# A change to a kernel

A Trainium2 kernel in raw Bass. Each change is traced through the code before it is run; then its result is given, and at the end why.

## The inputs

The reference program's inputs, by name, type and shape:

~~~text
x: float32 [3125, 64]
src: int32 [53125]
dst: int32 [53125]
edge_attr_8: float32 [53125, 8]
L0_gnn_Wq: float32 [64, 64]
L0_gnn_bq: float32 [64]
L0_gnn_Wk: float32 [64, 64]
L0_gnn_bk: float32 [64]
L0_gnn_Wv: float32 [64, 64]
L0_gnn_bv: float32 [64]
L0_gnn_Wo: float32 [64, 64]
L0_gnn_bo: float32 [64]
L1_gnn_W_P_w: float32 [64, 128]
L1_gnn_W_P_b: float32 [128]
L1_gnn_W_pos: float32 [1, 128]
L1_gnn_qT: float32 [2, 128, 128]
L1_gnn_kT: float32 [2, 128, 128]
L1_gnn_vT: float32 [2, 128, 128]
L1_gnn_ln_scale: float32 [2, 128]
L1_gnn_ln_bias: float32 [2, 128]
L1_gnn_inv_w: float32 [128, 64]
L1_gnn_inv_b: float32 [64]
~~~

## The kernel

This version passes the check below. Parts that the changes do not touch are left out, as marked.

~~~python
from contextlib import ExitStack
import concourse.bass as bass
from concourse import mybir
P = 128
N = 3125
E = 53125
D0, H0 = 64, 8
DM, H1 = 128, 4
LAYERS = 2
NB = -(-N // P)
NPAD = NB * P
TG = 4
SLOTS = 4
RING = 10
HI = 32
W0P = 2 + H0
VW0 = D0 + H0
PB = 512 // VW0
BIG = 1.0e38
CB = 4
EC = -(-E // P)
TAIL = E - (EC - 1) * P
EG = 4
# ... lines 24 to 29 stand in the diff
FAR = -1000
EARLY, BESIDE, BETWEEN = 104, 0, 8
PC = EC // 4
C = -(-NB // CB)
OWN = [(c, range(c * CB, min(c * CB + CB, NB))) for c in range(C)]
# ... lines 35 to 41 stand in the diff
    ALU = mybir.AluOpType
    ACT = mybir.ActivationFunctionType
    AX = mybir.AxisListType
    ds = bass.ds
    ctx = ExitStack()
    with ctx:
        def sb(name, shape, dt=f32):
            return ctx.enter_context(nc.sbuf_tensor(name, shape, dt))
        def dram(name, shape, dt=f32):
            return nc.dram_tensor(name, shape, dt, kind="Internal").ap()
        def sem(name):
            return ctx.enter_context(nc.semaphore(name))
        def sems(name, n):
            return [sem(f"{name}{k}") for k in range(n)]
        sorted_d = dram("sorted_d", [P * T, W0P])
        grouped_d = dram("grouped_d", [P * T, 2], i32)
        segT0_d = dram("segT0_d", [T, P], bf16)
        segT1_d = dram("segT1_d", [T, P], bf16)
        kv0_d = dram("kv0_d", [NPAD, 2 * D0])
        kv1_d = [dram(f"kv1_{l}_d", [NPAD, 2 * DM]) for l in range(LAYERS)]
        ident = sb("ident", [P, P])
        ident16 = sb("ident16", [P, P], f16)
        ones_below = sb("ones_below", [P, 2 * P])
        ones, below = ones_below[:, 0:P], ones_below[:, P:2 * P]
        above = sb("above", [P, P])
        after = sb("after", [P, P])
        iota = sb("iota", [P, P])
        iota16 = sb("iota16", [P, P], f16)
        ones16 = sb("ones16", [P, P], f16)
        node = sb("node", [P, 1])
        S0 = sb("S0", [P, T, W0P])
        rows0 = sb("rows0", [P, EC], i32)
        gate0 = sb("gate0", [P, T + 1])
        blk_bc = gate0[:, 0:T]
        seg0 = sb("seg0", [P, T])
        tiles = sb("tiles", [P, T], i32)
        blk0, off0, blk1 = tiles[0:1, :], tiles[32:33, :], tiles[64:65, :]
        span0 = sb("span0", [1, HI], i32)
        pay1 = sb("pay1", [P, EC, 2], i32)
        rows1 = sb("rows1", [P, EC], i32)
        S1 = sb("S1", [P, T, 2], i32)
        seg1 = gate0[:, 0:T]
        arena = sb("arena", [P, T * D0 + 256])
        work = sb("work", [P, 5632])
        def taker(tensor, taken):
            at = [taken]
            def take(*shape, dt=f32):
                size = 1
                for n in shape:
                    size *= n
                words = size if dt in (f32, i32) else -(-size // 2)
                ap = tensor[:, at[0]:at[0] + words]
                at[0] += words
                if dt is not f32:
                    ap = ap.bitcast(dt)[:, 0:size]
                if len(shape) == 2:
                    ap = ap.rearrange("p (a b) -> p a b", a=shape[0])
                if len(shape) == 3:
                    ap = ap.rearrange("p (a b c) -> p a b c", a=shape[0], b=shape[1])
                return ap
            return take
        take = taker(arena, 18944)
        src1, dst1 = take(EC, dt=i32), take(EC, dt=i32)
# ... lines 105 to 117 stand in the diff
        lane_i = take(QUAD * EG, dt=i32)
        cnt, incl, seed = take(P)[0:HI], take(P)[0:HI], take(P)[0:HI]
        look = take(4)[0:HI]
        look16 = take(2, dt=f16)[0:HI]
        per_lane = take(QUAD * EG)
        tiles_i = take(2, dt=i32)[0:HI, 0:1]
        tiles_f, ends0 = (take(1)[0:HI] for _ in range(2))
        ge0 = take(T)[0:HI]
        iota_t = take(T)[0:HI]
        step0 = take(3, T)[32:33]
        attr = work[:, P:P + EC * H0].rearrange("p (a b) -> p a b", a=EC)
        kvst = attr.rearrange("p a b -> p (a b)")[:, 0:NB * 2 * D0].rearrange("p (a b) -> p a b", a=NB)
        take = taker(arena, 0)
        A1 = take(NB, EC, dt=f16)
        M1 = take(NB, PC)
        hs_early = A1.rearrange("p a b -> p (a b)").bitcast(f32)[:, 0:NB * D0].rearrange("p (a b) -> p a b", a=NB)
        sq_early = A1.rearrange("p a b -> p (a b)").bitcast(f32)[:, NB * D0:2 * NB * D0].rearrange("p (a b) -> p a b", a=NB)
        ones1 = take(EC)
        place_f = take(EC)
        blk_i, place1, hi1, lo1 = (take(EC, dt=i32) for _ in range(4))
        blk_f = take(EC, dt=f16)
# ... lines 139 to 144 stand in the diff
        emb = take(NB, DM)
        res = take(NB, DM)
        embT = take(2, CB * P)
        dev = take(2, CB, DM)
        qkv = take(NB, 3 * DM)
        hs, sq = take(NB, D0), take(NB, D0)
        more_kv = [take(TG, 2 * DM) for _ in range(RING - SLOTS)]
        diff = work[:, 0:P]
        take = taker(work, 0)
        RT = take(2, TG * P)
        segb = take(4, BC * P, dt=bf16)
        prod = take(2, TG, DM)
        vw = take(3, TG, DM)
        take = taker(work, 2 * TG * P)
        bwd = take(H0 + 1, T + 2)
        take = taker(work, 2 * TG * P + 4 * BC * P // 2 + 2 * TG * DM)
        vw0 = take(2, TG, VW0)
        xs = sb("xs", [P, NB, D0])
        mean = sb("mean", [P, NB])
        var = sb("var", [P, NB])
        W0 = sb("W0", [D0 + 1, 3 * D0])
        Wo = sb("Wo", [D0 + 1, D0])
        Wp = sb("Wp", [D0 + 2, DM])
        W1 = sb("W1", [P, LAYERS, 3, DM])
        lns = sb("lns", [P, LAYERS])
        lnb = sb("lnb", [P, LAYERS])
        lns_bc = sb("lns_bc", [P, DM])
        lnb_bc = sb("lnb_bc", [P, DM])
        invw = sb("invw", [P, D0])
        invb = sb("invb", [P, D0])
        eps = sb("eps", [P, 1])
        kv = sb("kv", [P, SLOTS, TG, 2 * DM])
        ring = [kv[:, n, :, :] for n in range(SLOTS)] + more_kv
# ... lines 178 to 182 left out
        q0 = chunks[:, 0:NB * D0].rearrange("p (a b) -> p a b", a=NB)
        take = taker(chunks, 0)
        chunk_f, chunk_b = take(H0 + 1, NB), take(H0 + 1, NB)
        meets, whole = take(NB), take(NB)
        meets_h, whole_h = take(H0, NB), take(H0, NB)
        CH = NB * H0 // 2
        carry = take(2, 2, P)[0:CH]
        link = take(2, P)[0:CH]
        lines = work[0:CH, 0:8 * P].rearrange("p (k a e) -> p k a e", k=4, a=2)
        red = sb("red", [P, 2, TG * H0])
        wts = sb("wts", [P, 3, TG, H1])
        rden = sb("rden", [P, NB, H0])
        PS = ctx.enter_context(nc.psum_tensor("PS", [P, 8 * 512], f32))
        banks = [PS[:, n * 512:(n + 1) * 512] for n in range(8)]
        s_turn = sem("s_turn")
        s_const = sem("s_const")
        s_mask = sem("s_mask")
        s_tail = sem("s_tail")
        s_ends = sem("s_ends")
        s_attr = sem("s_attr")
        s_v = sem("s_v")
        s_key = sem("s_key")
        s_oh = sem("s_oh")
        s_ohu = sem("s_ohu")
        s_scan = sem("s_scan")
        s_tiles = sem("s_tiles")
        s_starts = sem("s_starts")
        s_seed = sem("s_seed")
        s_look0 = sem("s_look0")
        s_ge0 = sem("s_ge0")
        s_blk0 = sem("s_blk0")
        s_span = sem("s_span")
        s_at = sem("s_at")
        s_ats = sem("s_ats")
        s_diag = sem("s_diag")
        s_bc = sem("s_bc")
        s_rank = sem("s_rank")
        s_look = sem("s_look")
        s_first = sem("s_first")
        s_h = sem("s_h")
        s_hs = sem("s_hs")
        s_more = sem("s_more")
        s_row = sem("s_row")
        s_pay = sem("s_pay")
        s_paya = sem("s_paya")
        s_sc0 = sem("s_sc0")
        s_pat = sem("s_pat")
        s_fill = sem("s_fill")
        s_S = sem("s_S")
        s_seg0 = sem("s_seg0")
        s_tot1 = sem("s_tot1")
        s_cnt1 = sem("s_cnt1")
        s_scan1 = sem("s_scan1")
        s_place1 = sem("s_place1")
        s_ge1 = sem("s_ge1")
        s_blk1 = sem("s_blk1")
        s_row1 = sem("s_row1")
        s_sc1 = sem("s_sc1")
        s_x = sem("s_x")
        s_w = sem("s_w")
        s_zero = sem("s_zero")
        s_var = sem("s_var")
        s_std = sem("s_std")
        s_hn = sem("s_hn")
        s_tp = sem("s_tp")
        s_ts = sem("s_ts")
        s_pj = sem("s_pj")
        s_pjs = sem("s_pjs")
        s_tab0 = sem("s_tab0")
        s_t0 = sem("s_t0")
        s_t0s = sem("s_t0s")
# ... lines 254 to 284 left out
        s_en = sem("s_en")
        s_emb = sem("s_emb")
        s_pq = sem("s_pq")
        s_qkv = sem("s_qkv")
        s_tab1 = sem("s_tab1")
        s_clear = sem("s_clear")
        s_dist1 = sem("s_dist1")
        s_R1 = sem("s_R1")
        s_RT1 = sem("s_RT1")
        s_qe1 = sem("s_qe1")
        s_prod1 = sem("s_prod1")
        s_red1 = sem("s_red1")
        s_clip1 = sem("s_clip1")
        s_exp1 = sem("s_exp1")
        s_vw1 = sem("s_vw1")
        s_sum1 = sem("s_sum1")
        s_num = sem("s_num")
        s_var1 = sem("s_var1")
        s_std1 = sem("s_std1")
        s_y = sem("s_y")
        s_yT = sem("s_yT")
        s_fin = sem("s_fin")
        s_add = sem("s_add")
        s_kv0 = sems("s_kv0_", SLOTS)
        s_kv1 = sems("s_kv1_", RING)
        s_segb0 = sems("s_segb0_", 4)
        s_segb1 = sems("s_segb1_", 4)
        vcount = [0]
        def vstep(ins):
            vcount[0] += 1
            ins.then_inc(s_v, 1)
            nc.vector.wait_ge(s_v, vcount[0])
# ... lines 317 to 326 stand in the diff
        SPAN = banks[6][0:1, 0:HI]
        COUNTS, BEFORE = banks[7][:, 0:NB], banks[7][:, 32:32 + NB]
        BLOCKS1 = banks[7][:, 0:T]
        def loads_sync(sp):
            most = (EC - 1) * P
            sp.wait_ge(s_tail, 1)
            for to, at in ((src1, src), (dst1, dst)):
                sp.dma_start(to[:, 0:EC - 1], at[0:most].rearrange("(p t) -> p t", p=P)).then_inc(s_ends, 16)
                sp.dma_start(to[0:TAIL, EC - 1:EC], at[most:E].rearrange("(p t) -> p t", t=1)
                             ).then_inc(s_ends, 16)
            load_x(sp)
            sp.dma_start(attr[:, 0:EC - 1, :], edge_attr[0:most].rearrange("(p t) h -> p t h", p=P)
                         ).then_inc(s_attr, 16)
            sp.dma_start(attr[0:TAIL, EC - 1, :], edge_attr[most:E]).then_inc(s_attr, 16)
            load_weights(sp)
            sp.wait_ge(s_pat, 1)
            sp.dma_start(sorted_d.rearrange("(p t) w -> p t w", p=P), S0[:, :, :]).then_inc(s_fill, 16)
            sp.dma_start(grouped_d.rearrange("(p t) w -> p t w", p=P), S1[:, :, :]).then_inc(s_fill, 16)
        def sorted_sync(sp):
            sp.wait_ge(s_sc0, 16 * EC)
            sp.wait_ge(s_tab0, 16 * C)
            sp.dma_start(S0[:, :, :], sorted_d.rearrange("(p t) w -> p t w", p=P)).then_inc(s_S, 16)
        iota_h = iota16[:, 0:HI].unsqueeze(1).to_broadcast([P, EG, HI])
        def onehots(g, b):
            cols = slice(g * EG, g * EG + EG)
            nc.vector.tensor_tensor(A16[:, b, :, :], iota_h, khi[:, cols].unsqueeze(2).to_broadcast([P, EG, HI]),
                                    ALU.is_equal)
            for j in range(EG):
                done = nc.vector.tensor_scalar(B16[:, b, j, :], iota16[:, :], klo[:, g * EG + j:g * EG + j + 1],
                                               None, ALU.is_equal)
            done.then_inc(s_oh, 1)
        def keys_vector(dve):
            dve.wait_ge(s_ends, 64)
            vstep(nc.vector.tensor_scalar(digit_i, dst1, 7, None, ALU.logical_shift_right))
            vstep(nc.vector.tensor_copy(khi, digit_i))
            vstep(nc.vector.tensor_scalar(digit_i, dst1, P - 1, None, ALU.bitwise_and))
            vstep(nc.vector.tensor_copy(klo, digit_i))
            nc.vector.tensor_scalar(keyc, dst1, -2048.0, None, ALU.add).then_inc(s_key, 1)
            dve.wait_ge(s_key, 1)
            dve.wait_ge(s_fill, 32)
            nc.vector.tensor_scalar(S0[:, 0:EC, 0:1], dst1.unsqueeze(2), 1.0, None, ALU.add)
# ... lines 368 to 383 stand in the diff
            nc.vector.tensor_copy(look16[:, 1:2], STARTS)
            vstep(nc.vector.tensor_copy(look[:, 1:2], STARTS))
            nc.vector.tensor_tensor(ends0, look[:, 1:2], tiles_f, ALU.add).then_inc(s_look0, 1)
            dve.wait_ge(s_look0, 1)
# ... lines 388 to 410 stand in the diff
                        group_step(dve, 1 + n // (2 * NB + 1), n % (2 * NB + 1))
                if s == QUAD - 1:
                    rows_vector(dve, q)
        def rows_vector(dve, q):
            more = MORE[q % 2]
            dve.wait_ge(s_first, (q + 1) * QUAD * EG)
            dve.wait_ge(s_more, q + 1)
            vstep(nc.vector.tensor_tensor(place, rank.rearrange("p a b -> p (a b)"),
                                          first.rearrange("p a b -> p (a b)"), ALU.add))
            vstep(nc.vector.reciprocal(per_lane, more[:, :, 0]))
            vstep(nc.vector.scalar_tensor_tensor(ratio, place, 0.5, per_lane, ALU.add, ALU.mult))
            vstep(nc.vector.tensor_copy(lane_i, ratio))
            vstep(nc.vector.tensor_copy(lane, lane_i))
            vstep(nc.vector.tensor_tensor(over, lane, ratio, ALU.is_gt))
            vstep(nc.vector.tensor_tensor(lane, lane, over, ALU.subtract))
            vstep(nc.vector.scalar_tensor_tensor(over, lane, 1.0, more[:, :, 0], ALU.mult, ALU.mult))
            vstep(nc.vector.scalar_tensor_tensor(lane, lane, float(T), over, ALU.mult, ALU.subtract))
            vstep(nc.vector.tensor_tensor(lane, lane, more[:, :, 1], ALU.add))
            nc.vector.tensor_tensor(rows0[:, q * QUAD * EG:(q + 1) * QUAD * EG], lane, place,
                                    ALU.add).then_inc(s_row, 1)
            dve.wait_ge(s_row, q + 1)
        def tables0_vector(dve):
            dve.wait_ge(s_blk0, 1)
            vstep(nc.vector.tensor_scalar(blk_bc, BLOCKS0, float(NB - 1), None, ALU.min))
            nc.vector.tensor_copy(blk0, blk_bc[0:1, :])
            for k in range(3):
                done = nc.vector.tensor_scalar(step0[:, k, :], blk_bc[32:33, :], float(PB * (k + 1)), float(512 - PB * VW0),
                                               ALU.is_ge, ALU.mult)
            vstep(done)
            vstep(nc.vector.tensor_tensor(step0[:, 0, :], step0[:, 0, :], step0[:, 1, :], ALU.add))
            vstep(nc.vector.tensor_tensor(step0[:, 0, :], step0[:, 0, :], step0[:, 2, :], ALU.add))
            vstep(nc.vector.scalar_tensor_tensor(off0, blk_bc[32:33, :], float(VW0), step0[:, 0, :], ALU.mult,
                                                 ALU.add))
# ... lines 444 to 501 stand in the diff
            act.wait_ge(s_attr, 32)
            act.wait_ge(s_fill, 32)
            nc.scalar.copy(S0[:, 0:EC - 1, 2:W0P], attr[:, 0:EC - 1, :])
            nc.scalar.copy(S0[0:TAIL, EC - 1, 2:W0P], attr[0:TAIL, EC - 1, :]).then_inc(s_paya, 1)
            act.wait_ge(s_paya, 1)
# ... lines 507 to 537 stand in the diff
                n = P if c < EC - 1 else TAIL
                gp.indirect_dma_start(
                    out=sorted_d, out_offset=bass.IndirectOffsetOnAxis(ap=rows0[0:n, c:c + 1], axis=0),
                    in_=S0[0:n, c, :], in_offset=None).then_inc(s_sc0, 16)
        def scatter1_gpsimd(gp, columns):
            for t in columns:
                n = P if t < EC - 1 else TAIL
                if t % PC == 0:
                    gp.wait_ge(s_row1, t // PC + 1)
                gp.indirect_dma_start(
                    out=grouped_d, out_offset=bass.IndirectOffsetOnAxis(ap=rows1[0:n, t:t + 1], axis=0),
                    in_=pay1[0:n, t, :], in_offset=None).then_inc(s_sc1, 16)
        def scatters_gpsimd(gp):
            gp.wait_ge(s_fill, 32)
            scatter1_gpsimd(gp, range(EARLY))
            gp.wait_ge(s_pay, 1)
            gp.wait_ge(s_paya, 1)
            at = EARLY
            for q in range(NQ):
                scatter0_gpsimd(gp, q)
                scatter1_gpsimd(gp, range(at, at + BESIDE))
                at += BESIDE
            scatter1_gpsimd(gp, range(at, at + BETWEEN))
        def group_vector(dve):
            vstep(nc.vector.tensor_scalar(blk_i, src1, 7, None, ALU.logical_shift_right))
            vstep(nc.vector.tensor_copy(blk_f, blk_i))
            nc.vector.tensor_scalar(pay1[:, :, 0:1], src1.unsqueeze(2), P - 1, None, ALU.bitwise_and)
            nc.vector.tensor_copy(pay1[:, :, 1:2], dst1.unsqueeze(2))
            nc.vector.memset(ones1, 1.0)
            for b in range(NB):
                done = nc.vector.tensor_scalar(A1[:, b, :], blk_f, float(b), None, ALU.is_equal, ALU.add,
                                               accum_out=tot1[:, b:b + 1])
            done.then_inc(s_tot1, 1)
# ... lines 571 to 574 left out
            vstep(nc.vector.tensor_tensor_scan(end1, ones[:, 0:NB], cnt1, 0.0, ALU.mult, ALU.add))
            vstep(nc.vector.tensor_tensor(base1, end1, cnt1, ALU.subtract))
            vstep(nc.vector.scalar_tensor_tensor(base1, base1, float(P), BEFORE, ALU.mult, ALU.add))
            vstep(nc.vector.tensor_scalar(base1, base1, -1.0, None, ALU.add))
            vstep(nc.vector.scalar_tensor_tensor(sel1, end1[0:NB, :], 1.0, ident[0:NB, 0:NB], ALU.mult,
                                                 ALU.mult, accum_out=endp1))
# ... lines 581 to 585 left out
        def group_step(dve, k, n):
            cols = slice(k * PC, (k + 1) * PC)
            if n < NB:
                if n == 0:
                    since(dve, s_row1, k)
                    if k == 0:
                        dve.wait_ge(s_tot1, 1)
                nc.vector.tensor_tensor_scan(M1[:, n, :], ones1[:, cols], A1[:, n, cols], base1[:, n:n + 1],
                                             ALU.mult, ALU.add).then_inc(s_scan1, 1)
            elif n < 2 * NB:
                b = n - NB
                if b == 0:
                    dve.wait_ge(s_scan1, (k + 1) * NB)
                    vstep(nc.vector.tensor_copy(base1, M1[:, :, PC - 1]))
                nc.vector.tensor_tensor(M1[:, b, :], M1[:, b, :], A1[:, b, cols], ALU.mult).then_inc(s_place1, 1)
            else:
# ... lines 602 to 606 left out
                nc.vector.scalar_tensor_tensor(rows1[:, cols], lo1[:, cols], float(T), hi1[:, cols], ALU.mult,
# ... lines 608 to 620 left out
        def constants_gpsimd(gp):
            kw = dict(allow_small_or_imprecise_dtypes=True)
            nc.gpsimd.memset(src1[:, EC - 1:EC], NPAD)
            nc.gpsimd.memset(dst1[:, EC - 1:EC], NPAD).then_inc(s_tail, 1)
# ... lines 625 to 634 left out
        def constants_vector(dve):
            nc.vector.memset(ones, 1.0)
            nc.vector.memset(ones16[:, :], 1.0)
            nc.vector.memset(zeros16, 0.0)
            dve.wait_ge(s_const, 1)
            nc.vector.tensor_scalar(ident[:, :], diff, 0.0, None, ALU.is_equal)
            nc.vector.tensor_scalar(ident16[:, :], diff, 0.0, None, ALU.is_equal)
            nc.vector.tensor_scalar(below[:, :], diff, 0.0, None, ALU.is_lt)
            nc.vector.tensor_scalar(after[:, :], diff, 1.0, None, ALU.is_equal)
            nc.vector.tensor_scalar(node[:, :], diff[:, 0:1], -1.0, None, ALU.mult)
# ... lines 645 to 675 left out
        def norm_vector(dve, n, dev_h, dev_sq):
# ... lines 677 to 679 left out
            vstep(nc.vector.tensor_scalar(mean[:, :], mean[:, :], 1.0 / D0, None, ALU.mult))
            vstep(nc.vector.tensor_tensor(dev_h, xs[:, :, :],
                                          mean[:, :].unsqueeze(2).to_broadcast([P, NB, D0]), ALU.subtract))
            vstep(nc.vector.tensor_tensor(dev_sq, dev_h, dev_h, ALU.mult))
            vstep(nc.vector.tensor_reduce(var[:, :], dev_sq, AX.X, ALU.add))
            nc.vector.tensor_scalar(var[:, :], var[:, :], 1.0 / D0, 1e-5, ALU.mult, ALU.add).then_inc(s_var, 1)
            dve.wait_ge(s_std, n + 1)
            vstep(nc.vector.reciprocal(var[:, :], var[:, :]))
            vstep(nc.vector.tensor_tensor(dev_h, dev_h,
                                          var[:, :].unsqueeze(2).to_broadcast([P, NB, D0]), ALU.mult))
# ... lines 690 to 693 left out
        def turned_scalar(act, n):
            for c, own in OWN:
                act.wait_ge(s_tp, n * C + c + 1)
                nc.scalar.copy(hT[0:D0, c * CB * P:(own[-1] + 1) * P],
                               banks[c][0:D0, 0:len(own) * P]).then_inc(s_ts, 1)
        def turned_tensor(pe, n, rows_h):
            pe.wait_ge(s_hn, n + 1)
            for c, own in OWN:
                for b in own:
                    done = nc.tensor.transpose(banks[c][0:D0, (b % CB) * P:(b % CB + 1) * P], rows_h[:, b, :],
                                               ident[:, :])
                done.then_inc(s_tp, 1)
            pe.wait_ge(s_ts, (n + 1) * C)
        def project0_tensor(pe):
            pe.wait_ge(s_w, wcount[0])
            for b in range(NB):
                since(pe, s_pjs, b - 3)
                nc.tensor.matmul(banks[b % 4][:, 0:3 * D0], hT[0:D0 + 1, b * P:(b + 1) * P], W0[:, :], start=True,
                                 stop=True).then_inc(s_pj, 1)
        def project0_scalar(act):
            for b in range(NB):
                act.wait_ge(s_pj, b + 1)
                nc.scalar.copy(q0[:, b, :], banks[b % 4][:, 0:D0])
                nc.scalar.copy(kvst[:, b, :], banks[b % 4][:, D0:3 * D0]).then_inc(s_pjs, 1)
# ... lines 718 to 722 left out
        def gather0_gpsimd(gp):
            gp.wait_ge(s_tab0, 16 * C)
            gp.wait_ge(s_S, 16)
            for g in range(NG):
                since(gp, s_prod0, g - SLOTS + 1)
                since(gp, s_vc, g - SLOTS + 1)
# ... lines 729 to 734 left out
        def seg0_vector(dve):
# ... lines 736 to 742 left out
            nc.vector.tensor_scalar(gate0[:, 1:T], gate0[:, 1:T], 2 * BIG, -BIG, ALU.mult, ALU.add).then_inc(s_gate, 1)
            dve.wait_ge(s_t0, 1)
            nc.vector.tensor_copy(segT, banks[7][0:T // 4, :].rearrange("p (a e) -> p a e", a=4)).then_inc(s_t0s, 1)
        def seg_tensor(pe, seg, ready, turned):
            pe.wait_ge(ready, 1)
            n = T // 4
            for a in range(4):
                done = nc.tensor.transpose(banks[7][0:n, a * P:(a + 1) * P], seg[:, a * n:(a + 1) * n],
                                           ident[:, :])
# ... lines 752 to 756 left out
        def spread0_sync(sp):
            for u in range(T // BC):
                since(sp, s_RT0, (u - 3) * (BC // TG))
                sp.dma_start(segb[:, u % 4, :], segT0_d[u * BC:(u + 1) * BC, :].rearrange("t e -> (t e)")
                             .partition_broadcast(P)).then_inc(s_segb0[u % 4], 16)
        def a_vector(dve):
            def one_hot_t(g):
                u = g // (BC // TG)
                dve.wait_ge(s_segb0[u % 4], 16 * (u // 4 + 1))
                since(dve, s_qe0, g - 1)
                at = (g % (BC // TG)) * TG * P
                nc.vector.tensor_scalar(RT[:, g % 2, :], segb[:, u % 4, at:at + TG * P], node[:, 0:1], None,
# ... lines 769 to 772 left out
            for g in range(NG):
# ... lines 774 to 777 left out
                since(dve, s_red0, g - 1)
                nc.vector.tensor_tensor(prod[:, g % 2, :, 0:D0], kv[:, g % SLOTS, :, 0:D0],
                                        banks[g % 2][:, 0:TG * D0].rearrange("p (j c) -> p j c", j=TG),
                                        ALU.mult).then_inc(s_prod0, 1)
                dve.wait_ge(s_prod0, g + 1)
                since(dve, s_lg0, g - 1)
# ... lines 784 to 787 left out
                at = S0[:, g * TG:(g + 1) * TG, 2:W0P]
                nc.vector.scalar_tensor_tensor(
                    at, red[:, g % 2, :].rearrange("p (j h) -> p j h", j=TG), (D0 // H0) ** -0.5, at,
                    ALU.mult, ALU.add).then_inc(s_lg0, 1)
        def load_tensor(table, g, most):
            _, got = nc.values_load_multi_w_load_instructions(
                table[:, g * TG:(g + 1) * TG], min_val=0, max_val=most, engines=[mybir.EngineType.PE])
            return got
        def a_tensor(pe):
            table = q0[:, :, :].rearrange("p b c -> p (b c)")
            for g in range(NG):
                blocks = load_tensor(blk0, g, NB - 1)
                pe.wait_ge(s_RT0, g + 1)
                since(pe, s_prod0, g - 1)
                for j in range(TG):
                    done = nc.tensor.matmul(banks[g % 2][:, j * D0:(j + 1) * D0], RT[:, g % 2, j * P:(j + 1) * P],
                                            table[:, ds(blocks[j] * D0, D0)], start=True, stop=True)
                done.then_inc(s_qe0, 1)
        def a_scalar(act):
            for g in range(NG):
                act.wait_ge(s_kv0[g % SLOTS], 16 * TG * (g // SLOTS + 1))
                nc.scalar.copy(values[:, g * TG:(g + 1) * TG, :], kv[:, g % SLOTS, :, D0:2 * D0]).then_inc(s_vc, 1)
# ... lines 810 to 822 left out
        def max_vector(dve):
# ... lines 824 to 841 left out
            vstep(nc.vector.tensor_scalar(whole, whole, 2 * BIG, -BIG, ALU.mult, ALU.add))
# ... lines 843 to 845 left out
            vstep(nc.vector.tensor_scalar(meets, meets, 2 * BIG, -BIG, ALU.mult, ALU.add))
# ... lines 847 to 867 left out
            for b in range(NB):
                at = fwd[:, 0:H0, ds(places0[b] + 1, 1)]
                vstep(nc.vector.tensor_tensor(at, at, into[:, 0, :, b:b + 1], ALU.max))
                at = bwd[:, 0:H0, ds(places0[b + 1], 1)]
                vstep(nc.vector.tensor_tensor(at, at, into[:, 1, :, b:b + 1], ALU.max))
# ... lines 873 to 876 left out
        def max_tensor(pe):
# ... lines 878 to 880 left out
            def turn(bank, pair):
                for n, rows_h in enumerate(pair):
                    flat = rows_h[:, 0:H0, :].rearrange("p h b -> p (h b)")
                    for k in range(2):
                        done = nc.tensor.transpose(bank[0:CH, (n * 2 + k) * P:(n * 2 + k + 1) * P],
                                                   flat[:, k * CH:(k + 1) * CH], ident[:, :])
# ... lines 887 to 891 left out
            for k in range(2):
                for a in range(2):
                    done = nc.tensor.transpose(banks[5][:, (k * 2 + a) * CH:(k * 2 + a + 1) * CH], carry[:, k, a, :],
                                               ident[0:CH, 0:CH])
            done.then_inc(s_carries, 1)
        def max_scalar(act):
            for n in range(2):
                act.wait_ge(s_turn, n + 1)
                nc.scalar.copy(lines[:, 2 * n:2 * n + 2, :, :],
# ... lines 901 to 903 left out
            at = S0[:, :, 2:W0P]
            nc.scalar.activation(at, at, ACT.Exp).then_inc(s_ex, 1)
            act.wait_ge(s_ex, 1)
        def b_vector(dve):
            dve.wait_ge(s_ex, 1)
            for g in range(NG):
                since(dve, s_sum0, g - SLOTS + 1)
# ... lines 911 to 915 left out
                since(dve, s_sum0, g - 1)
                nc.vector.tensor_tensor(
# ... lines 918 to 920 left out
                    ALU.mult).then_inc(s_vw0, 1)
        def b_scalar(act):
            for g in range(NG):
                since(act, s_sum0, g - 1)
                nc.scalar.copy(vw0[:, g % 2, :, D0:VW0], S0[:, g * TG:(g + 1) * TG, 2:W0P]).then_inc(s_wb, 1)
        def b_tensor(pe):
            pe.wait_ge(s_clear0, 1)
            for g in range(NG):
# ... lines 929 to 932 left out
                for j in range(TG):
                    done = nc.tensor.matmul(PS[:, ds(places[j], VW0)], R[:, g % SLOTS, j, :], vw0[:, g % 2, j, :],
                                            start=False, stop=True, skip_group_check=True)
# ... lines 936 to 938 left out
        def out0_vector(dve):
# ... lines 940 to 946 left out
            for sums, lo, hi in PARTS:
                done = nc.vector.tensor_tensor(
                    hs[:, lo:hi, :].rearrange("p b (h d) -> p b h d", h=H0),
                    sums[:, :, 0:D0].rearrange("p b (h d) -> p b h d", h=H0),
                    rden[:, lo:hi, :].unsqueeze(3).to_broadcast([P, hi - lo, H0, D0 // H0]), ALU.mult)
# ... lines 952 to 969 left out
        def seg1_sync(sp):
            sp.wait_ge(s_sc1, 16 * EC)
# ... lines 972 to 989 left out
        def embed_tensor(pe):
            for c, own in OWN:
                w = len(own) * P
                lo = c * CB * P
                since(pe, s_eTs, c - 1)
                nc.tensor.matmul(banks[c % 2][:, 0:w], Wp[:, :], hT[:, lo:lo + w], start=True,
                                 stop=True).then_inc(s_eT, 1)
                since(pe, s_en, c - 1)
# ... lines 998 to 1002 left out
        def project1_tensor(pe, l, c, own):
            pe.wait_ge(s_eTs, l * C + c + 1)
            for b in own:
                n = l * NB + b
                since(pe, s_qkv, n - 1)
# ... lines 1008 to 1011 left out
        def project1_scalar(act, l, c, own):
            for b in own:
                n = l * NB + b
                act.wait_ge(s_pq, n + 1)
                nc.scalar.copy(qkv[:, b, :], banks[6 + n % 2][:, 0:3 * DM]).then_inc(s_qkv, 1)
        def embed_scalar(act):
            for c, own in OWN:
# ... lines 1019 to 1022 left out
                nc.scalar.copy(embT[:, c % 2, 0:w], banks[c % 2][:, 0:w]).then_inc(s_eTs, 1)
# ... lines 1024 to 1039 left out
        def gather1_gpsimd(gp, l):
# ... lines 1041 to 1043 left out
            for g in range(NG):
                n = l * NG + g
                s = n % RING
                since(gp, s_vw1, n - RING + 1)
# ... lines 1048 to 1052 left out
        def c_vector(dve, l):
            def one_hot_t(g):
# ... lines 1055 to 1058 left out
                since(dve, s_qe1, n - 1)
                at = (g % (BC // TG)) * TG * P
                nc.vector.tensor_scalar(RT[:, g % 2, :], segb[:, (n // (BC // TG)) % 4, at:at + TG * P],
                                        node[:, 0:1], None, ALU.is_equal).then_inc(s_RT1, 1)
            def logits(g):
# ... lines 1064 to 1067 left out
                nc.vector.tensor_tensor(prod[:, g % 2, :, :], ring[s][:, :, 0:DM],
                                        banks[7].rearrange("p (j c) -> p j c", j=TG),
                                        ALU.mult).then_inc(s_prod1, 1)
                dve.wait_ge(s_prod1, n + 1)
                since(dve, s_exp1, n - 1)
# ... lines 1073 to 1078 left out
            def weigh(g):
# ... lines 1080 to 1082 left out
                since(dve, s_sum1, n - 2)
                nc.vector.tensor_tensor(
# ... lines 1085 to 1087 left out
                    ALU.mult).then_inc(s_vw1, 1)
# ... lines 1089 to 1096 left out
        def c_scalar(act, l):
            def one_hot(g):
                n = l * NG + g
                s = n % SLOTS
                since(act, s_sum1, n - SLOTS + 1)
# ... lines 1102 to 1112 left out
            for g in range(NG):
# ... lines 1114 to 1117 left out
                since(act, s_sum1, n - 2)
                nc.scalar.activation(wts[:, n % 3, :, :].rearrange("p j h -> p (j h)"),
                                     red[:, g % 2, 0:TG * H1], ACT.Exp).then_inc(s_exp1, 1)
        def c_tensor(pe, l):
# ... lines 1122 to 1126 left out
            def expand(g):
                n = l * NG + g
                pe.wait_ge(s_RT1, n + 1)
                since(pe, s_prod1, n)
                table = qkv.rearrange("p b c -> p (b c)")
                for j in range(TG):
                    done = nc.tensor.matmul(banks[7][:, j * DM:(j + 1) * DM], RT[:, g % 2, j * P:(j + 1) * P],
                                            table[:, ds(blocks[g % 3][j] * (3 * DM), DM)], start=True, stop=True)
                done.then_inc(s_qe1, 1)
            def sums(g):
# ... lines 1137 to 1140 left out
                for j in range(TG):
                    nc.tensor.matmul(PS[:, ds(blocks[g % 3][j] * DM, DM)], R[:, s, j, :], vw[:, n % 3, j, :],
                                     start=False, stop=True, skip_group_check=True)
                    done = nc.tensor.matmul(PS[:, ds(blocks[g % 3][j] * H1 + NB * DM, H1)], R[:, s, j, :],
                                            wts[:, n % 3, j, :], start=False, stop=True, skip_group_check=True)
# ... lines 1146 to 1155 left out
        def post_vector(dve, l):
            last = l == LAYERS - 1
            def residual(i, c, own):
                lo, hi = own[0], own[-1] + 1
                nc.vector.tensor_tensor(
# ... lines 1161 to 1163 left out
                    ALU.mult).then_inc(s_num, 1)
# ... lines 1165 to 1167 left out
                vstep(nc.vector.tensor_scalar(mean[:, lo:hi], mean[:, lo:hi], 1.0 / DM, None, ALU.mult))
# ... lines 1169 to 1171 left out
                vstep(nc.vector.tensor_tensor(dev[:, i % 2, 0:hi - lo, :], res[:, lo:hi, :], res[:, lo:hi, :],
                                              ALU.mult))
                nc.vector.tensor_reduce(var[:, lo:hi], dev[:, i % 2, 0:hi - lo, :], AX.X,
                                        ALU.add).then_inc(s_var1, 1)
            def norm(i, c, own):
# ... lines 1177 to 1179 left out
                nc.vector.tensor_tensor(res[:, lo:hi, :], res[:, lo:hi, :],
                                        var[:, lo:hi].unsqueeze(2).to_broadcast([P, hi - lo, DM]),
                                        ALU.mult).then_inc(s_y, 1)
# ... lines 1183 to 1195 left out
            if not last:
                for c, own in OWN:
# ... lines 1198 to 1200 left out
                    vstep(nc.vector.tensor_tensor(emb[:, lo:hi, :], res[:, lo:hi, :],
                                                  lns_bc[:, :].unsqueeze(1).to_broadcast(to), ALU.mult))
                    vstep(nc.vector.tensor_tensor(emb[:, lo:hi, :], emb[:, lo:hi, :],
                                                  lnb_bc[:, :].unsqueeze(1).to_broadcast(to), ALU.add))
        def post_scalar(act, l):
# ... lines 1206 to 1210 left out
            def features(i, c, own):
# ... lines 1212 to 1221 left out
                if l < LAYERS - 1:
                    before = sum(len(FIRST[m][1]) for m in range(i))
                    for m, b in enumerate(own):
                        n = (l + 1) * NB + before + m
                        act.wait_ge(s_pq, n + 1)
                        nc.scalar.copy(qkv[:, b, :], banks[6 + n % 2][:, 0:3 * DM]).then_inc(s_qkv, 1)
# ... lines 1228 to 1232 left out
        def post_tensor(pe, l):
            for i, (c, own) in enumerate(FIRST):
                pe.wait_ge(s_y, l * C + i + 1)
                pe.wait_ge(s_num, l * C + i + 1)
                for b in own:
                    done = nc.tensor.transpose(banks[c][:, (b % CB) * P:(b % CB + 1) * P], res[:, b, :],
                                               ident[:, :])
                done.then_inc(s_yT, 1)
                pe.wait_ge(s_eTs, (l + 1) * C + i + 1)
                if l < LAYERS - 1:
                    before = sum(len(FIRST[m][1]) for m in range(i))
                    for m, b in enumerate(own):
                        n = (l + 1) * NB + before + m
                        since(pe, s_qkv, n - 1)
# ... lines 1247 to 1250 left out
                else:
                    since(pe, s_add, i - 1)
# ... lines 1253 to 1281 left out
        def _(gp):
# ... lines 1283 to 1285 left out
            scatter1_gpsimd(gp, range(EARLY + NQ * BESIDE + BETWEEN, EC))
# ... lines 1287 to 1372 left out
~~~

## The check

Each version is built for the chip and then run in the instruction-level simulator with its race detector on. The run must end, and the outputs must be finite and agree with the reference within bounds. A version can fail by a data race, a semaphore race, a deadlock, NaN or inf, wrong values, a read of memory that it has not written, or a refusal by the build. The simulator fills memory that was never written with NaN and refuses most reads of bytes that still belong to an earlier tile.

## Change 1, to the kernel above

~~~diff
--- before.py
+++ after.py
@@ -24,6 +24,8 @@
 NEG = EC // EG
 QUAD = 4
 NQ = NEG // QUAD
+ONES = 16
+AHEAD = 4
 T = 440
 NG = T // TG
 BC = 8
@@ -35,7 +37,7 @@
 FIRST = [OWN[C - 1]] + OWN[:C - 1]
 assert NB % CB == 1 and N % P and EC % (EG * QUAD) == 0 and NPAD - N < P
 assert T * P + P > E + NB * (P - 1) and T % BC == 0 and BC % TG == 0
-assert EC % 4 == 0 and EARLY <= PC and EARLY + NQ * BESIDE + BETWEEN < EC
+assert EC % 4 == 0 and NEG % AHEAD == 0 and ONES % AHEAD == 0 and EARLY <= PC and EARLY + NQ * BESIDE + BETWEEN < EC
 def build(nc, x, src, dst, edge_attr, wq, bq, wk, bk, wv, bv, wo, bo, wp, wpb, wpos, qT, kT, vT,
           ln_scale, ln_bias, inv_w, inv_b, out):
     f32, i32, f16, bf16 = mybir.dt.float32, mybir.dt.int32, mybir.dt.float16, mybir.dt.bfloat16
@@ -105,13 +107,9 @@
         digit_i = take(EC, dt=i32)
         khi = take(EC, dt=f16)
         klo, keyc = take(EC), take(EC)
-        A16 = take(2, EG, HI, dt=f16)
-        B16 = take(2, EG, P, dt=f16)
-        AT = take(2, EG, P)[0:HI]
-        AT16 = take(2, EG, P, dt=f16)[0:HI]
-        diag = take(2 * EG, P, dt=f16)
+        diag = take(4 * EG, P, dt=f16)
         zeros16 = take(P, dt=f16)
-        Hs = take(2, P)[0:HI]
+        Hs = take(4, P)[0:HI]
         scr, scr2 = take(2, 2 * P), take(2, P)
         rank, first = take(QUAD, EG), take(QUAD, EG)
         place, ratio, lane, over = (take(QUAD * EG) for _ in range(4))
@@ -139,6 +137,10 @@
         tot1, cnt1, end1, base1, ge1 = take(NB), take(NB), take(NB), take(NB), take(T)[0:NB]
         cnt1_i = take(NB, dt=i32)
         sel1, endp1 = take(NB)[0:NB], take(2)[0:NB, 0:1]
+        A16 = take(ONES, EG * HI, dt=f16).rearrange("p g (j e) -> p g j e", j=EG)
+        B16 = take(ONES, EG * P, dt=f16).rearrange("p g (j e) -> p g j e", j=EG)
+        AT = take(3, EG, P)[0:HI]
+        AT16 = take(3, EG, P, dt=f16)[0:HI]
         values = arena[:, 0:T * D0].rearrange("p (t c) -> p t c", c=D0)
         segT = arena[:, T * D0:T * D0 + 256].bitcast(bf16).rearrange("p (a e) -> p a e", a=4)[0:T // 4]
         take = taker(arena, 0)
@@ -317,10 +319,11 @@
         def since(eng, semaphore, value):
             if value > 0:
                 eng.wait_ge(semaphore, value)
-        H = banks[0][0:HI, 0:P]
-        KEYS = [banks[2 + n][:, 0:2 * P] for n in range(2)]
-        LOOK = [banks[4 + n][:, 0:2 * P] for n in range(2)]
-        ATP = banks[6].bitcast(f16)[0:HI, 0:EG * P].rearrange("p (j e) -> p j e", j=EG)
+        H = [banks[0][0:HI, n * P:(n + 1) * P] for n in range(2)]
+        KEYS = [banks[2 + n // 2][:, (n % 2) * 2 * P:(n % 2 + 1) * 2 * P] for n in range(AHEAD)]
+        LOOK = [banks[4 + n // 2][:, (n % 2) * 2 * P:(n % 2 + 1) * 2 * P] for n in range(AHEAD)]
+        ATP = [banks[6].bitcast(f16)[0:HI, n * EG * P:(n + 1) * EG * P].rearrange("p (j e) -> p j e", j=EG)
+               for n in range(2)]
         MORE = [banks[n][:, 0:QUAD * EG * 2].rearrange("p (c k) -> p c k", k=2) for n in (1, 7)]
         STARTS = banks[7][0:HI, 0:1]
         BLOCKS0 = banks[7][:, 0:T]
@@ -368,16 +371,18 @@
             nc.vector.tensor_copy(S0[:, 0:EC, 1:2].bitcast(i32), src1.unsqueeze(2)).then_inc(s_pay, 1)
         def sort_vector(dve):
             for g in range(NEG):
-                since(dve, s_ohu, g - 1)
-                onehots(g, g % 2)
-            dve.wait_ge(s_ohu, NEG)
-            vstep(nc.vector.tensor_copy(cnt, H))
+                if g % AHEAD == 0:
+                    since(dve, s_ohu, (g - ONES) // AHEAD + 1)
+                onehots(g, g % ONES)
+            dve.wait_ge(s_ohu, NEG // AHEAD)
+            vstep(nc.vector.tensor_copy(cnt, H[0]))
             vstep(nc.vector.tensor_tensor_scan(incl, ones[0:HI, :], cnt, 0.0, ALU.mult, ALU.add))
             nc.vector.tensor_tensor(seed, incl, cnt, ALU.subtract).then_inc(s_seed, 1)
             vstep(nc.vector.tensor_scalar(tiles_i, incl[:, P - 1:P], float(P - 1), None, ALU.add))
             vstep(nc.vector.tensor_scalar(tiles_i, tiles_i, 7, None, ALU.logical_shift_right))
             nc.vector.tensor_copy(tiles_f, tiles_i).then_inc(s_tiles, 1)
-            onehots(0, 0)
+            for g in range(2):
+                onehots(g, g)
             dve.wait_ge(s_tiles, 1)
             nc.vector.tensor_scalar(look16[:, 0:1], tiles_f, 1.0, None, ALU.max)
             dve.wait_ge(s_starts, 1)
@@ -388,23 +393,23 @@
             nc.vector.tensor_scalar(ge0, iota_t, ends0, None, ALU.is_ge).then_inc(s_ge0, 1)
             tables0_vector(dve)
             for g in range(NEG):
-                b, q, s = g % 2, g // QUAD, g % QUAD
-                if g + 1 < NEG:
-                    dve.wait_ge(s_h, g * (EG // 2) + 1)
-                    since(dve, s_first, g * EG)
-                    onehots(g + 1, 1 - b)
+                b, q, s = g % ONES, g // QUAD, g % QUAD
+                if g + 2 < NEG:
+                    since(dve, s_look, (g + 3 - ONES) * (EG // 2))
+                    since(dve, s_first, (g + 3 - ONES) * EG)
+                    onehots(g + 2, (g + 2) % ONES)
                 for j in range(EG):
                     c = g * EG + j
                     u, k = c // 2, c % 2
                     since(dve, s_first, c - 1)
                     dve.wait_ge(s_bc, u + 1)
                     nc.vector.scalar_tensor_tensor(
-                        scr[:, k, 0:(k + 1) * P], KEYS[u % 2][:, 0:(k + 1) * P], keyc[:, c:c + 1],
+                        scr[:, k, 0:(k + 1) * P], KEYS[u % AHEAD][:, 0:(k + 1) * P], keyc[:, c:c + 1],
                         ones_below[:, (1 - k) * P:2 * P], ALU.is_equal, ALU.mult,
                         accum_out=rank[:, s, j:j + 1]).then_inc(s_rank, 1)
                     dve.wait_ge(s_look, u + 1)
                     nc.vector.scalar_tensor_tensor(
-                        scr2[:, k, :], LOOK[u % 2][:, k * P:(k + 1) * P], 1.0, B16[:, b, j, :], ALU.mult, ALU.mult,
+                        scr2[:, k, :], LOOK[u % AHEAD][:, k * P:(k + 1) * P], 1.0, B16[:, b, j, :], ALU.mult, ALU.mult,
                         accum_out=first[:, s, j:j + 1]).then_inc(s_first, 1)
                     if 0 <= c - QUAD * EG < 3 * (2 * NB + 1):
                         n = c - QUAD * EG
@@ -444,58 +449,69 @@
             nc.vector.tensor_copy(span0[:, :], SPAN).then_inc(s_span, 1)
             vstep(nc.vector.tensor_scalar(blk_bc, blk_bc, float(P), 1.0, ALU.mult, ALU.add))
         def sort_tensor(pe):
-            nc.tensor.matmul(H, zeros16[:, 0:HI], zeros16, start=True, stop=True, skip_group_check=True)
-            def count(b, j):
-                return nc.tensor.matmul(H, A16[:, b, j, :], B16[:, b, j, :], start=False,
+            nc.tensor.matmul(H[0], zeros16[:, 0:HI], zeros16, start=True, stop=True, skip_group_check=True)
+            nc.tensor.matmul(H[1], zeros16[:, 0:HI], zeros16, start=True, stop=True, skip_group_check=True)
+            def count(n, b, j):
+                return nc.tensor.matmul(H[n], A16[:, b, j, :], B16[:, b, j, :], start=False,
                                         stop=True, skip_group_check=True)
+            def count_pair(n, u):
+                c = 2 * u
+                count(n, (c // EG) % ONES, c % EG)
+                return count(n, (c // EG) % ONES, c % EG + 1)
             for g in range(NEG):
                 pe.wait_ge(s_oh, g + 1)
                 for j in range(EG):
-                    done = count(g % 2, j)
-                done.then_inc(s_ohu, 1)
+                    done = count(0, g % ONES, j)
+                if g % AHEAD == AHEAD - 1:
+                    done.then_inc(s_ohu, 1)
             pe.wait_ge(s_seed, 1)
-            nc.tensor.matmul(H, ident[0:HI, 0:HI], seed, start=True, stop=True,
-                             skip_group_check=True).then_inc(s_h, 1)
+            for n in range(2):
+                done = nc.tensor.matmul(H[n], ident[0:HI, 0:HI], seed, start=True, stop=True, skip_group_check=True)
+            done.then_inc(s_h, 1)
             pe.wait_ge(s_tiles, 1)
             nc.tensor.matmul(STARTS, above[0:HI, 0:HI], tiles_f, start=True, stop=True).then_inc(s_starts, 1)
-            def transposes(g, b):
+            def transposes(g):
                 pe.wait_ge(s_oh, NEG + g + 1)
-                since(pe, s_ats, g)
+                since(pe, s_ats, g - 1)
                 for j in range(EG):
-                    done = nc.tensor.transpose(ATP[:, j, :], A16[:, b, j, :], ident16[:, :])
+                    done = nc.tensor.transpose(ATP[g % 2][:, j, :], A16[:, g % ONES, j, :], ident16[:, :])
                 done.then_inc(s_at, 1)
             pe.wait_ge(s_look0, 1)
             nc.tensor.matmul(SPAN, look[:, 1:2], ident[0:HI, 0:HI], start=True, stop=True)
             pe.wait_ge(s_ge0, 1)
             nc.tensor.matmul(BLOCKS0, ones[0:HI, :], ge0, start=True, stop=True).then_inc(s_blk0, 1)
             pe.wait_ge(s_span, 1)
-            transposes(0, 0)
+            transposes(0)
+            count_pair(1, 0).then_inc(s_h, 1)
+            transposes(1)
             for g in range(NEG):
-                b, q, s = g % 2, g // QUAD, g % QUAD
+                q, s = g // QUAD, g % QUAD
                 pe.wait_ge(s_ats, g + 1)
                 if s == 0:
                     since(pe, s_row, q - 1)
                 for k in range(EG // 2):
                     u = g * (EG // 2) + k
-                    n = u % 2
+                    n = u % AHEAD
                     pe.wait_ge(s_hs, u + 1)
-                    count(b, 2 * k)
-                    count(b, 2 * k + 1).then_inc(s_h, 1)
+                    done = count_pair(u % 2, u)
+                    if u + 1 < EC // 2:
+                        done = count_pair(u % 2, u + 1)
+                    done.then_inc(s_h, 1)
                     pe.wait_ge(s_diag, 2 * u + 2)
-                    since(pe, s_rank, 2 * u - 2)
-                    at = (2 * u) % (2 * EG)
+                    since(pe, s_rank, 2 * (u - AHEAD) + 2)
+                    at = (2 * u) % (4 * EG)
                     nc.tensor.matmul(KEYS[n], ones16[:, :], diag[:, at:at + 2, :].rearrange("p a e -> p (a e)"),
                                      start=True, stop=True).then_inc(s_bc, 1)
-                    since(pe, s_first, 2 * u - 2)
+                    since(pe, s_first, 2 * (u - AHEAD) + 2)
                     for j in range(2):
-                        done = nc.tensor.matmul(LOOK[n][:, j * P:(j + 1) * P], AT[:, b, 2 * k + j, :], Hs[:, n, :],
-                                                start=True, stop=True)
+                        done = nc.tensor.matmul(LOOK[n][:, j * P:(j + 1) * P], AT[:, g % 3, 2 * k + j, :],
+                                                Hs[:, u % 4, :], start=True, stop=True)
                     done.then_inc(s_look, 1)
                     for j in range(2 * k, 2 * k + 2):
-                        more = nc.tensor.matmul(MORE[q % 2][:, s * EG + j, :], AT16[:, b, j, :], look16[:, 0:2],
+                        more = nc.tensor.matmul(MORE[q % 2][:, s * EG + j, :], AT16[:, g % 3, j, :], look16[:, 0:2],
                                                 start=True, stop=True)
-                    if g + 1 < NEG and k == 0:
-                        transposes(g + 1, 1 - b)
+                    if g + 2 < NEG and k == 0:
+                        transposes(g + 2)
                 if s == QUAD - 1:
                     more.then_inc(s_more, 1)
         def payload_scalar(act):
@@ -507,31 +523,33 @@
         def sort_scalar(act):
             act.wait_ge(s_key, 1)
             def diagonal(c):
-                nc.scalar.activation(diag[:, c % (2 * EG), :], ident16[:, :], ACT.Copy,
+                nc.scalar.activation(diag[:, c % (4 * EG), :], ident16[:, :], ACT.Copy,
                                      scale=keyc[:, c:c + 1]).then_inc(s_diag, 1)
-            def transposed(g, b):
+            def transposed(g):
                 act.wait_ge(s_at, g + 1)
-                nc.scalar.copy(AT16[:, b, :, :], ATP)
-                nc.scalar.copy(AT[:, b, :, :], ATP).then_inc(s_ats, 1)
-            def table(n, slot):
-                act.wait_ge(s_h, n)
-                nc.scalar.copy(Hs[:, slot, :], H).then_inc(s_hs, 1)
-            for c in range(EG):
+                nc.scalar.copy(AT16[:, g % 3, :, :], ATP[g % 2])
+                nc.scalar.copy(AT[:, g % 3, :, :], ATP[g % 2]).then_inc(s_ats, 1)
+            def table(u):
+                act.wait_ge(s_h, u + 1)
+                since(act, s_look, u - 3)
+                nc.scalar.copy(Hs[:, u % 4, :], H[u % 2]).then_inc(s_hs, 1)
+            for c in range(2 * EG):
                 diagonal(c)
-            table(1, 0)
-            transposed(0, 0)
+            table(0)
+            transposed(0)
+            table(1)
+            transposed(1)
             for g in range(NEG):
                 for k in range(EG // 2):
                     u = g * (EG // 2) + k
-                    if u + 1 < EC // 2:
-                        since(act, s_look, u)
-                        table(u + 2, (u + 1) % 2)
-                    if g + 1 < NEG:
-                        since(act, s_bc, u - 1)
-                        diagonal(2 * u + EG)
-                        diagonal(2 * u + EG + 1)
-                if g + 1 < NEG:
-                    transposed(g + 1, 1 - g % 2)
+                    if u + 2 < EC // 2:
+                        table(u + 2)
+                    if g + 2 < NEG:
+                        since(act, s_bc, u - 3)
+                        diagonal(2 * u + 2 * EG)
+                        diagonal(2 * u + 2 * EG + 1)
+                if g + 2 < NEG:
+                    transposed(g + 2)
         def scatter0_gpsimd(gp, q):
             gp.wait_ge(s_row, q + 1)
             for c in range(q * QUAD * EG, (q + 1) * QUAD * EG):
~~~

### Trace

1. The hunks in order.
 - Constants: ONES=16 and AHEAD=4 are added, with divisibility asserts.
 - First arena taker: diag grows to 16 slots and Hs to 4. A16, B16, AT and AT16 leave it.
 - Second arena taker: A16 and B16 come back with 16 slots, AT and AT16 with 3, after endp1.
 - PSUM: H becomes two 128-column halves of bank 0. KEYS has four halves in banks 2 and 3, LOOK four in banks 4 and 5, ATP two in bank 6.
 - sort_vector: s_ohu is counted per four groups, one-hots run two groups ahead, and slots are taken modulo 16 and 4.
 - sort_tensor: two zero matmuls, two seed matmuls, count_pair, and transposes two groups ahead.
 - sort_scalar: tables two pairs ahead, diagonals 8 columns ahead, transposed copies two groups ahead.

2. Space. NB=25, EC=416, PC=104, NEG=104, T=440. The second taker, in words: A1 5200, M1 2600 (7800), ones1 and place_f 832 (8632), four int arrays 1664 (10296), blk_f 208 (10504), tot1 to base1 100 and ge1 440 (11044), cnt1_i 25, sel1 25, endp1 2 (11096). Then A16 1024 (12120), B16 4096 (16216), AT 1536 (17752), AT16 768 (18520). The first taker starts at 18944, so src1 is not touched. The first taker itself needs about 7376 words and ends near 26320 of 28416.

3. Could another early tenant use words 11096 to 18520? hs_early and sq_early lie in words 0 to 3200. emb, res, dev and qkv serve later phases. values is written only after `act.wait_ge(s_kv0[...])`, which lies behind the gathers, S, the scatters and every s_row. No printed early access lands there.

4. First pass over the one-hots. At g=16 the wait is (16-16)//4+1=1, so groups 0 to 3 have been counted before slots 0 to 3 are rewritten. At g=100 the wait is 22, covering groups up to 87, while slots 4 to 7 last held groups 84 to 87. The final wait of 26 equals 104/4. Then onehots(0) and onehots(1) raise s_oh to 106, which transposes(1) needs.

5. Second pass. Iteration g writes slot (g+2)%16, last holding group g-14. At g=14 the waits are s_look>=2 and s_first>=4, so both pairs of group 0 are finished. PE issues the count before LOOK for each pair, and matmuls complete in program order, so A16 is free; s_first frees B16. This reuse is ordered.

6. diag and Hs. diagonal(2u+8) reuses the slot of pair u-4, and `since(act, s_bc, u - 3)` shows that pair consumed. Hs[u%4] last served u-4, and `since(act, s_look, u - 3)` covers it. KEYS[u%4] waits s_rank>=2(u-4)+2, both columns of u-4; LOOK waits the same count on s_first.

7. AT and ATP. transposed(g+2) overwrites the slot of group g-1. It waits s_at>=g+3, raised by transposes issued at group g, k=0, behind all MORE matmuls of group g-1. transposes(g+2) waits s_ats>=g+1, so ATP[g%2] has been copied.

8. Could the engines wait in a ring? s_h is 1 after the seeds, 2 after count_pair(1,0), and u+3 after step u. table(u+2) wants u+3. PE step 0 wants s_hs>=1, s_diag>=2 and s_ats>=1, all supplied by the ACT prologue. That prologue wants s_h>=2 and s_at>=2, both issued before the PE loop. At the last pair, u=207, no table follows and the s_h increment has no waiter. No cycle appears.

9. Are the intended table contents right? table(u) needs seed plus pairs 0 to u-1. H[1] receives seed plus pair 0 for table 1. Step u adds pairs u and u+1 to H[u%2] for table u+2. The plan is arithmetically sound if both halves accumulate.

10. Do both halves accumulate? The counts use `start=False`, so they depend on the written bits. H[0] and H[1] are columns 0 to 127 and 128 to 255 of bank 0, both on partitions 0 to 31, one quadrant. The Trainium skill's PSUM page says a first matmul clears the bits of the whole 2 KiB bank on the quadrants written, leaving the data.
 - Zeroing: the H[1] zero matmul clears H[0]'s bits. The first count then overwrites a zero, which equals adding to it, so this pass is harmless.
 - Seeding: `for n in range(2): ... matmul(H[n], ident[0:HI, 0:HI], seed, start=True` writes H[0] first. The n=1 matmul then clears H[0]'s bits. H[0] keeps the seed as data, with bits clear.

11. Following it. table(0) reads H[0]=seed, still right. count_pair(1,0) adds to H[1], whose bits are set, so table(1) is right. At u=0, `count_pair(u % 2, u)` writes H[0] with start=False and clear bits, so column 0's counts overwrite the seed. The later counts add to that. Thus table(2) holds pairs 0 and 1 without the seed, and so does every later even table, up to 206. `skip_group_check=True` removes the check that might have objected.

12. Effect. LOOK for even u from 2 on lacks the per-node starting offset, so `first` is too small and `place` is wrong for about half the columns. Row numbers stay finite and non-negative, since place only shrinks to a within-node count. Scatters then land on rows of other edges and overwrite them. sorted_d was prefilled under s_fill, so unwritten memory is not the symptom.

13. Bank sharing. ACT reads H[0] for table(0) after s_h=1, while PE may run count_pair(1,0) into H[1], in the same bank and quadrant. KEYS, LOOK and ATP halves overlap similarly between PE and their readers. The same PSUM page calls such simultaneous access a collision even at disjoint columns. The bytes are disjoint and byte-level order holds in steps 5 to 7; whether the race detector works by bank is not shown. This is the competing way to fail, along with duplicate scatter rows being flagged.

14. Weighing. The lost seed in H[0] is certain on every schedule, because all these matmuls sit on one in-order queue. The bank overlap depends on timing and on the detector. The forecast is finite wrong values from mis-sorted edges, with a bank conflict as the second possibility.

Verdict before the run: it gives wrong values (chance of passing: 8 in 100).

### Result

The version failed with a data race.

~~~text
PsumBankConflict: PSUM bank conflict (core 0): PE WRITE(PS) and the earlier Activation READ(PS) both use PSUM bank 0, partitions 0-31, and nothing orders them: the earlier instruction is Activation instruction #11 and engine PE is only synchronized with Activation instructions through #0.
Prior Instruction I-18207 : ACT TensorCopy wait:S[s_h]>=1 out=[dt.float32@arena_set+22320:[[28416, 32], [1, 128]]] in=[dt.float32@PS_set:[[4096, 32], [1, 128]]]  update:S[s_hs]++1
Current Instruction I-23237 :  PE Matmult out=[dt.float32@PS_set+128:[[4096, 32], [1, 128]]] in=[dt.float16@arena_set+24240:[[56832, 128], [1, 128]], dt.float16@arena_set+22192:[[56832, 128], [1, 32]]] start_tensor_calc=False stop_tensor_calc=True tile_size=(128, 32) tile_position=(0, 0) 
~~~

## Trying a fix

Step 13: PE #23237, the count into H[1] at PS+128, meets ACT #18207's read of H[0], bank 0. KEYS, LOOK and ATP share the slip. Repair needs bank-level order: waits for H and ATP, one bank per pair. Step 10's cleared bits need one seed start.

~~~diff
--- before.py
+++ after.py
@@ -321,6 +321,6 @@
                 eng.wait_ge(semaphore, value)
         H = [banks[0][0:HI, n * P:(n + 1) * P] for n in range(2)]
-        KEYS = [banks[2 + n // 2][:, (n % 2) * 2 * P:(n % 2 + 1) * 2 * P] for n in range(AHEAD)]
-        LOOK = [banks[4 + n // 2][:, (n % 2) * 2 * P:(n % 2 + 1) * 2 * P] for n in range(AHEAD)]
+        KEYS = [banks[2 + n][:, 0:2 * P] for n in range(AHEAD)]
+        LOOK = [banks[2 + n][:, 2 * P:4 * P] for n in range(AHEAD)]
         ATP = [banks[6].bitcast(f16)[0:HI, n * EG * P:(n + 1) * EG * P].rearrange("p (j e) -> p j e", j=EG)
                for n in range(2)]
@@ -404,9 +404,9 @@
                     since(dve, s_first, c - 1)
                     dve.wait_ge(s_bc, u + 1)
+                    dve.wait_ge(s_look, u + 1)
                     nc.vector.scalar_tensor_tensor(
                         scr[:, k, 0:(k + 1) * P], KEYS[u % AHEAD][:, 0:(k + 1) * P], keyc[:, c:c + 1],
                         ones_below[:, (1 - k) * P:2 * P], ALU.is_equal, ALU.mult,
                         accum_out=rank[:, s, j:j + 1]).then_inc(s_rank, 1)
-                    dve.wait_ge(s_look, u + 1)
                     nc.vector.scalar_tensor_tensor(
                         scr2[:, k, :], LOOK[u % AHEAD][:, k * P:(k + 1) * P], 1.0, B16[:, b, j, :], ALU.mult, ALU.mult,
@@ -467,5 +467,5 @@
             pe.wait_ge(s_seed, 1)
             for n in range(2):
-                done = nc.tensor.matmul(H[n], ident[0:HI, 0:HI], seed, start=True, stop=True, skip_group_check=True)
+                done = nc.tensor.matmul(H[n], ident[0:HI, 0:HI], seed, start=n == 0, stop=True, skip_group_check=True)
             done.then_inc(s_h, 1)
             pe.wait_ge(s_tiles, 1)
@@ -473,5 +473,5 @@
             def transposes(g):
                 pe.wait_ge(s_oh, NEG + g + 1)
-                since(pe, s_ats, g - 1)
+                since(pe, s_ats, g)
                 for j in range(EG):
                     done = nc.tensor.transpose(ATP[g % 2][:, j, :], A16[:, g % ONES, j, :], ident16[:, :])
@@ -483,4 +483,5 @@
             pe.wait_ge(s_span, 1)
             transposes(0)
+            pe.wait_ge(s_hs, 1)
             count_pair(1, 0).then_inc(s_h, 1)
             transposes(1)
@@ -493,5 +494,5 @@
                     u = g * (EG // 2) + k
                     n = u % AHEAD
-                    pe.wait_ge(s_hs, u + 1)
+                    pe.wait_ge(s_hs, min(u + 2, EC // 2))
                     done = count_pair(u % 2, u)
                     if u + 1 < EC // 2:
@@ -500,8 +501,8 @@
                     pe.wait_ge(s_diag, 2 * u + 2)
                     since(pe, s_rank, 2 * (u - AHEAD) + 2)
+                    since(pe, s_first, 2 * (u - AHEAD) + 2)
                     at = (2 * u) % (4 * EG)
                     nc.tensor.matmul(KEYS[n], ones16[:, :], diag[:, at:at + 2, :].rearrange("p a e -> p (a e)"),
                                      start=True, stop=True).then_inc(s_bc, 1)
-                    since(pe, s_first, 2 * (u - AHEAD) + 2)
                     for j in range(2):
                         done = nc.tensor.matmul(LOOK[n][:, j * P:(j + 1) * P], AT[:, g % 3, 2 * k + j, :],
~~~

Each write to bank 0 or 6 now follows every ACT read there. A pair's bank is read after its LOOK and rewritten after both columns of pair u-4. The second seed finds clear bits and overwrites, so both tables keep it. New risk is a ring: table u+1 needs only PE step u-1, and min caps the last wait at 208. Transposes g+2 need transposed g+1, whose inputs are earlier. Left-out bank users remain the main doubt. Chance of passing: 80 in 100.

The patched version passed the check.

The run confirms that all the patches together pass, values included, though not on a chip; no hunk was run alone, so the seed change is unproven by itself. It cures the fault. Given up are, among others, the overlap of count `u` with the copy of table `u + 1`, of the rank step with its pair's LOOK, and of `transposes(g)` with the copy of group `g - 1`. The second ATP half now adds no overlap and could go. The same holds for the second half of H: step `u` waits until table `u + 1` is copied, so a single H that adds pair `u + 1` there would serve for table `u + 2`.

## Why change 1 failed

The rule comes from the message, and the Trainium skill's PSUM page agrees: two engines on one bank and 32-partition quadrant conflict even at disjoint columns. Before the change, a single H was rewritten only after `s_hs`, KEYS and LOOK had a bank per slot, and one ATP waited for `s_ats`.

The second fault has its own rule: a matmul with `start=True` clears the written bits of the whole bank on its quadrants.

A chip is harmed when the accesses overlap in time: the page gives `PSUM_COLLISION` and wrong reads. It is harmed besides by the lost seed.

The trace in hindsight. Step 13 held the real pair, "ACT reads H[0] for table(0) after s_h=1, while PE may run count_pair(1,0) into H[1]", but left open whether the detector works by bank. The check fails a version for a data race, and the page's rule is bank by quadrant.

Step 14 then ranked it as timing-dependent. The missing wait before `count_pair(1, 0)` is in the code, and the message objects to missing order. The conflict also comes earlier than any wrong output: it is met in the prologue, before the table loop.

Steps 10 and 11, the lost seed, follow from the page's zero-region rule; no run reached that result. The patched version removes it with `start=n == 0`: the second seed finds clear bits in its columns and overwrites, and the first half's bits stay set. The shared KEYS, LOOK and ATP halves noted in step 13 were not run to a report; the patched version gives each of the four pair slots one bank and makes each group's transposes wait for all earlier ATP copies.

To carry over. When two PSUM buffers share a bank, as the two column halves do here, check every access to one against each other engine's accesses to the other by bank and 32-partition quadrant, and find the wait that orders them. Check also what `start=True` on one buffer does to the written bits of the other, where a later matmul is meant to accumulate.
